# A change to a kernel

A Trainium2 kernel in Tile for eight cores. Each change is traced through the code before it is run; then its result is given, and at the end why.

## The inputs

From the reference program:

~~~python
kernel_name = 'mk_seq_preln_d1_jaxref_r8_403096'
~~~

The reference program's inputs, by name, type and shape, before any split over the cores:

~~~text
L0_attn_inputs: bfloat16 [8, 1024, 128]
L0_attn_ln_gamma: bfloat16 [128]
L0_attn_ln_beta: bfloat16 [128]
L0_attn_Wq: bfloat16 [16, 16]
L0_attn_bq: bfloat16 [16]
L0_attn_Wk: bfloat16 [16, 16]
L0_attn_bk: bfloat16 [16]
L0_attn_Wv: bfloat16 [16, 16]
L0_attn_bv: bfloat16 [16]
L0_attn_Wp: bfloat16 [16, 16]
L0_attn_u_bias: bfloat16 [8, 16]
L0_attn_v_bias: bfloat16 [8, 16]
L0_attn_Wo: bfloat16 [128, 128]
L0_attn_bo: bfloat16 [128]
L0_ffn_Wr1: bfloat16 [128, 64]
L0_ffn_br1: bfloat16 [64]
L0_ffn_ln_scale: bfloat16 [64]
L0_ffn_ln_bias: bfloat16 [64]
L0_ffn_Wr2: bfloat16 [64, 8]
L0_ffn_br2: bfloat16 [8]
L0_ffn_W1: bfloat16 [8, 128, 1024]
L0_ffn_b1: bfloat16 [8, 1024]
L0_ffn_W2: bfloat16 [8, 512, 128]
L0_ffn_b2: bfloat16 [8, 128]
~~~

## The kernel

This version passes the check below. Parts that the changes do not touch are left out, as marked.

~~~python
import math
import numpy as np
import concourse.bass as bass
import concourse.tile as tile
from concourse import mybir
BF = mybir.dt.bfloat16
F32 = mybir.dt.float32
AF = mybir.ActivationFunctionType
OP = mybir.AluOpType
AX = mybir.AxisListType
S, E, H, DH, NT = 1024, 128, 8, 16, 8
NEX, FF = 8, 512
ISC = 1.0 / math.sqrt(128.0)
NPRE = 4
BOUND2 = 64.0 * 75.0 * 75.0
def input_shard_spec():
    return {"L0_attn_inputs": (("core_a", "core_b", "hbm"), None, None)}
def _consts():
    import ml_dtypes
    bf = ml_dtypes.bfloat16
    p = np.arange(128)
    h, c = p // 16, p % 16
# ... lines 23 to 28 left out
        g, hl = divmod(h[i], 4)
# ... lines 30 to 39 left out
    M = (p[:, None] > p[None, :]).astype(float)
# ... lines 41 to 62 left out
    C = np.cos(w[:, None] * n)
    Sn = np.sin(w[:, None] * n)
    PE = np.where((p % 2 == 0)[:, None], Sn, C)[:, :1024]
    trig = np.stack([C[:, 1023::-1], Sn[:, 1023::-1], C[:, 1:1025], Sn[:, 1:1025], PE])
    return small.astype(bf), offs, trig.astype(bf), ident.astype(np.float32)
def kernel(tc, ins, outs):
    nc = tc.nc
    out = outs[0][:, :, :]
    I = {k.replace("L0_attn_", "a_").replace("L0_ffn_", "f_"): v[(slice(None),) * len(v.shape)] for k, v in ins.items()}
    V, A, G, T, SY = nc.vector, nc.scalar, nc.gpsimd, nc.tensor, nc.sync
# ... lines 73 to 75 left out
    id32_d = nc.inline_tensor(id32_np, name="cid32")
    from contextlib import ExitStack
    with ExitStack() as ctx:
        pool = ctx.enter_context(tc.sbuf_pool(name="pers", bufs=1))
        ps = ctx.enter_context(tc.psum_pool(name="ps", bufs=1))
        def sc(shape, dt=F32):
            return ps.tile(shape, dt, name="sc", tag="sc", bufs=2)
        def acc(shape, dt=F32):
            return ps.tile(shape, dt, name="acc", tag="acc", bufs=3)
        def cxt(shape, dt=F32):
            return ps.tile(shape, dt, name="cx", tag="cx", bufs=1)
        def t_(shape, dt, name):
            return pool.tile(shape, dt, name=name, tag=name)
        work = ctx.enter_context(tc.sbuf_pool(name="work", bufs=1))
        eps = t_([128, 4], F32, "eps")
        G.memset(eps[:, 0:1], 1e-10)
# ... lines 92 to 94 left out
        junk = t_([128, 8], F32, "junk")
        A.activation(out=junk[:, 0:1], in_=eps[:, 3:4], func=AF.Sqrt)
        x_sb = t_([128, NT, E], BF, "x_sb")
        xv = I["a_inputs"][0].rearrange("(h p t) e -> h p t e", h=2, p=128)
        for hf in range(2):
# ... lines 100 to 102 left out
        A.dma_start(out=cs[:, 0:256], in_=small_d[:, 0:256])
# ... lines 104 to 112 left out
        trigs = [work.tile([128, 1024], BF, name="trig%d" % i, tag="gg", bufs=4) for i in range(4)] + [t_([128, 1024], BF, "trig4")]
# ... lines 114 to 117 left out
        def con(n):
            o, w = offs[n]
            return cs[:, o:o + w]
        bvb = t_([128, 16], BF, "bvb")
        SY.dma_start(out=bvb[:], in_=I["a_bv"].partition_broadcast(128))
        bob = t_([128, 128], BF, "bob")
# ... lines 124 to 140 left out
        big = pool.tile([128, 16384 if NPRE > 2 else 8192], BF, name="w1r", tag="big", bufs=1)
# ... lines 142 to 150 left out
        def wexp(dst, i):
            G.tensor_tensor(out=dst, in0=bd3, in1=wrep[:, i, :].unsqueeze(1).broadcast_to([128, 8, 16]), op=OP.mult)
# ... lines 153 to 157 left out
        def ln_stats(src, t0, t1, st, mv):
            for t in range(t0, t1):
                V.bn_stats(out=st[:, t, :], in_=src[:, t, :])
            for t in range(t0, t1):
                V.bn_aggr(out=mv[:, t, :], in_=st[:, t, :])
# ... lines 163 to 165 left out
        zq = work.tile([128, 2048], BF, name="zq", tag="gT", bufs=3)
# ... lines 167 to 171 left out
        for hf in range(2):
# ... lines 173 to 188 left out
        A.activation(out=junk[:, 1:2], in_=r0[:, 7:8], func=AF.Exp)
# ... lines 190 to 192 left out
        V.tensor_copy(out=wpT[:], in_=wpT_ps[:])
# ... lines 194 to 196 left out
        tCA = work.tile([128, 1032], BF, name="tCA", tag="pt", bufs=8)
        tSA = work.tile([128, 1032], BF, name="tSA", tag="pt", bufs=8)
        tCB = work.tile([128, 1032], BF, name="tCB", tag="pt", bufs=8)
        tSB = work.tile([128, 1032], BF, name="tSB", tag="pt", bufs=8)
        G.memset(tCB[:, 1024:1032], 0.0)
        G.memset(tSB[:, 1024:1032], 0.0)
        QA = t_([128, 2, 1024], BF, "QA")
        QB = t_([128, 2, 1024], BF, "QB")
        K = t_([128, 2, 1032], BF, "K")
        G.memset(K[:, :, 1024:1032], 0.0)
        pbias = t_([128, 2, 2], F32, "pbias")
        def P(n, g):
            return con(n)[:, 128 * g:128 * g + 128]
        def wg(i, g):
            return wpad[:, i, 4 * g:4 * g + 4].rearrange("p h d -> p (h d)")
        H2 = [slice(0, 512), slice(512, 1024)]
        for sl in H2:
            qp = acc([128, 512])
            T.matmul(qp[:], lhsT=wbd[:, 0].rearrange("p h d -> p (h d)"), rhs=xnT[:, sl], start=True, stop=True)
            A.activation(out=qh[:, sl], in_=qp[:], func=AF.Identity, bias=colf[:, 6:7])
            ap_ = acc([128, 512])
            T.matmul(ap_[:], lhsT=wpT[:], rhs=qh[:, sl], start=True, stop=True)
            A.activation(out=a[:, sl], in_=ap_[:], func=AF.Copy)
            V.tensor_tensor(out=tCA[:, sl], in0=a[:, sl], in1=trigs[0][:, sl], op=OP.mult)
            V.tensor_tensor(out=tSA[:, sl], in0=a[:, sl], in1=trigs[1][:, sl], op=OP.mult)
        pb_ps = acc([128, 2, 2])
        for g in range(2):
            T.matmul(pb_ps[:, g, :], lhsT=P("P0", g), rhs=colb[:], start=(g == 0), stop=True, skip_group_check=True)
        V.tensor_copy(out=pbias[:], in_=pb_ps[:])
        for sl in H2:
            G.tensor_tensor(out=tSB[:, sl], in0=a[:, sl], in1=trigs[3][:, sl], op=OP.mult)
            V.tensor_tensor(out=tCB[:, sl], in0=a[:, sl], in1=trigs[2][:, sl], op=OP.mult)
        def projK(g, hf, eng=None):
            sl = H2[hf]
            kp = acc([128, 512])
            T.matmul(kp[:], lhsT=wg(1, g), rhs=xnT[:, sl], start=True, stop=False)
            T.matmul(kp[:], lhsT=P("P1", g), rhs=trigs[4][:, sl], start=False, stop=True)
            if eng is None:
                V.tensor_scalar(out=K[:, g, sl], in0=kp[:], scalar1=pbias[:, g, 1:2], scalar2=None, op0=OP.add)
            else:
                A.activation(out=K[:, g, sl], in_=kp[:], func=AF.Identity, bias=pbias[:, g, 1:2])
        def projQ(g, A_, hf, eng=None):
            sl = H2[hf]
            qp = acc([128, 512])
            rs = sl if A_ else slice(512 * hf + 1, 512 * hf + 513)
            T.matmul(qp[:], lhsT=wg(0, g), rhs=xnT[:, sl], start=True, stop=False)
            T.matmul(qp[:], lhsT=P("P1", g), rhs=(tCA if A_ else tCB)[:, rs], start=False, stop=False)
            T.matmul(qp[:], lhsT=P("P2" if A_ else "P2n", g), rhs=(tSA if A_ else tSB)[:, rs], start=False, stop=True)
            dst = (QA if A_ else QB)[:, g, sl]
            if eng is None:
                V.tensor_scalar(out=dst, in0=qp[:], scalar1=pbias[:, g, 0:1], scalar2=None, op0=OP.add)
            else:
                A.activation(out=dst, in_=qp[:], func=AF.Identity, bias=pbias[:, g, 0:1])
        for hf in range(2):
            projK(0, hf)
        for hf in range(2):
            projQ(0, False, hf, A)
        for hf in range(2):
            projQ(0, True, hf, A)
        Vt = t_([128, NT, 8, 32], BF, "Vt")
        Vs = t_([128, NT, 8, 16], BF, "Vs")
        G.memset(Vt[:], 0.0)
        G.memset(Vt[:, :, :, 16:17], 1.0)
        wv = wbd[:, 2].rearrange("p h d -> p (h d)")
        bv4 = bvb[:].unsqueeze(1).broadcast_to([128, 32, 16])
        def projV(s):
            for hf in range(2):
                vp = acc([128, 4, 128])
                for t in range(4):
                    if s == 0:
                        cl = xnT[:, 512 * hf + 128 * t:512 * hf + 128 * t + 128]
                    else:
                        cl = xnT[:, 512 * hf + t + 1:512 * hf + t + 510:4]
                    T.matmul(vp[:, t], lhsT=cl, rhs=wv, start=(t == 0), stop=True, skip_group_check=True)
                dst = Vt[:, 4 * hf:4 * hf + 4, :, 0:16] if s == 0 else Vs[:, 4 * hf:4 * hf + 4]
                V.tensor_tensor(out=dst.rearrange("p t h d -> p (t h) d"), in0=vp[:].rearrange("p t (h d) -> p (t h) d", h=8), in1=bv4, op=OP.add)
        projV(0)
        prod = t_([128, 2, 1024], BF, "prod")
        Es = t_([128, NT, 8], F32, "Es")
        xbo = t_([128, NT, 128], F32, "xbo")
        x2 = t_([128, NT, 128], F32, "x2")
        Mi = t_([128, 128], mybir.dt.int16, "Mi")
        V.tensor_copy(out=Mi[:], in_=con("M"))
        Mb = Mi[:].unsqueeze(1).broadcast_to([128, 4, 128])
        def superdiag():
            ep = acc([128, NT, 8])
            for g in range(2):
                V.tensor_tensor(out=prod[:, g], in0=QA[:, g], in1=K[:, g, 1:1025], op=OP.mult)
            for t in range(NT):
                o = 512 * (t // 4) + t % 4
                for g in range(2):
                    T.matmul(ep[:, t, 4 * g:4 * g + 4], lhsT=prod[:, g, o:o + 509:4], rhs=con("selE"), start=(t == 0 and g == 0), stop=True, skip_group_check=True)
            A.activation(out=Es[:], in_=ep[:], func=AF.Exp, scale=ISC)
            V.tensor_tensor(out=Es[:], in0=Es[:], in1=con("emask").rearrange("p (t h) -> p t h", t=NT), op=OP.mult)
            G.tensor_tensor(out=xbo[:], in0=x_sb[:], in1=bob[:].unsqueeze(1).broadcast_to([128, NT, 128]), op=OP.add)
        sqt = {}
        sqs = {}
        nrm = t_([128, 4], F32, "nrm")
        nr1 = t_([1, 4], F32, "nr1")
        flag = t_([1, 1], mybir.dt.int32, "flag")
        def bound_sq(i):
            src = [a[:, 0:1024], QA[:, 0], QA[:, 1], K[:, 0, 0:1024], K[:, 1, 0:1024]][i]
            if i % 2 == 0:
                sqt[i // 2] = work.tile([128, 2048], BF, name="sq", tag="gT", bufs=3)
            sqs[i] = sqt[i // 2][:, 1024 * (i % 2):1024 * (i % 2) + 1024]
            V.tensor_tensor(out=sqs[i], in0=src, in1=src, op=OP.mult)
        def bound_max():
            bp = acc([128, 3, 8, 8])
            for t in range(NT):
                for i in range(5):
                    o = ((i + 1) // 2, 4 * ((i + 1) % 2)) if i else (0, 0)
                    w = 4 if i else 8
                    T.matmul(bp[:, o[0], t, o[1]:o[1] + w], lhsT=sqs[i][:, 128 * t:128 * t + 128], rhs=con("selE") if i else con("sel8"),
                             start=(t == 0 and i == 0), stop=True, skip_group_check=True)
            V.tensor_reduce(out=nrm[:, 0:3], in_=bp[:].rearrange("p i t h -> p i (t h)"), op=OP.max, axis=AX.X)
            np_ = acc([1, 3, 128])
            for i in range(3):
                T.transpose(np_[:, i], nrm[:, i:i + 1], id32[:])
            V.tensor_reduce(out=nr1[:, 0:3], in_=np_[:], op=OP.max, axis=AX.X)
            V.tensor_tensor(out=nr1[:, 1:2], in0=nr1[:, 1:2], in1=nr1[:, 2:3], op=OP.mult)
            V.scalar_tensor_tensor(out=nr1[:, 3:4], in0=nr1[:, 0:1], scalar=8.0, in1=nr1[:, 1:2], op0=OP.mult, op1=OP.add)
            V.tensor_scalar(out=flag[:], in0=nr1[:, 3:4], scalar1=BOUND2, scalar2=None, op0=OP.is_le)
        w1p = t_([128, NEX, 2 * FF], BF, "w1p")
        def prep_w1(e, j):
            wp_ = acc([128, 512])
            T.matmul(wp_[:], lhsT=con("Mp"), rhs=w1[:, e, 512 * j:512 * j + 512], start=True, stop=True)
            V.tensor_copy(out=w1p[:, e, 512 * j:512 * j + 512], in_=wp_[:])
            if j == 1:
                SY.dma_start(out=w1p[0:1, e], in_=I["f_b1"][e:e + 1, :])
        def segs_of(qf, kt):
            d = kt - 4 * qf
            if 0 <= d < 4:
                sg = []
                if d > 0:
                    sg.append((QB, 0, 0, 128 * d))
                if d < 3:
                    sg.append((QA, 128 * d, 128 * (d + 1), 512 - 128 * (d + 1)))
                return sg, 384
            return [(QA if d < 0 else QB, 0, 0, 512)], 512
        pts = {}
        def score_item(qf, g, kt, pr):
            q0 = 512 * qf
            segs, n = segs_of(qf, kt)
            sp = sc([128, 2, 512])
            for si, (Qx, po, qo, w) in enumerate(segs):
                for j in range(2):
                    hl = 2 * pr + j
                    rr = slice(32 * hl, 32 * hl + 32)
                    T.matmul(sp[:, j, po:po + w], lhsT=K[rr, g, 128 * kt:128 * kt + 128], rhs=Qx[rr, g, q0 + qo:q0 + qo + w],
                             start=(si == 0), stop=True, skip_group_check=True)
            pt_ = work.tile([128, 1032], BF, name="pt", tag="pt", bufs=8)
            pt = pt_[:, 0:1024].rearrange("p (j q) -> p j q", j=2)
            A.activation(out=pt[:, :, 0:n], in_=sp[:, :, 0:n], func=AF.Exp, scale=ISC)
            qc = 128 * kt - 1 - q0
            if 0 <= qc < 512:
                V.memset(pt[0:1, :, qc:qc + 1], 0.0)
            pts[qf, g, kt, 2 * pr] = pt[:, 0]
            pts[qf, g, kt, 2 * pr + 1] = pt[:, 1]
        def diag_item(qf, g, hl):
            q0 = 512 * qf
            rr = slice(32 * hl, 32 * hl + 32)
            sb_ = acc([128, 4, 128])
            sa_ = acc([128, 4, 128])
            for tl, Qx in ((sb_, QB), (sa_, QA)):
                for t in range(4):
                    tt = slice(q0 + 128 * t, q0 + 128 * t + 128)
                    T.matmul(tl[:, t], lhsT=K[rr, g, tt], rhs=Qx[rr, g, tt], start=(t == 0), stop=True, skip_group_check=True)
            V.copy_predicated(out=sa_[:], mask=Mb, data=sb_[:])
            pt = work.tile([128, 4, 128], BF, name="ptd", tag="ptd", bufs=8)
            A.activation(out=pt[:], in_=sa_[:], func=AF.Exp, scale=ISC)
            G.affine_select(out=pt[:], in_=pt[:], pattern=[[0, 4], [-1, 128]], compare_op=OP.not_equal, fill=0.0, base=-1, channel_multiplier=1)
            pts[qf, g, "d", hl] = pt[:].rearrange("p t q -> p (t q)")
        cxs = {}
        cTs = {}
        def pv(qf, g, u, first, last):
            if first:
                cxs[qf, g] = cxt([128, 512])
            cx = cxs[qf, g]
            if u == "d":
                sgl = [(4 * qf + t, 128 * t, 128 * t, 128) for t in range(4)]
            else:
                sgl = [(u, po, qo, w) for (_, po, qo, w) in segs_of(qf, u)[0]]
            for si, (kt, po, qo, w) in enumerate(sgl):
                for hl in range(4):
                    T.matmul(cx[32 * hl:32 * hl + 32, qo:qo + w], lhsT=Vt[:, kt, 4 * g + hl, :], rhs=pts[qf, g, u, hl][:, po:po + w],
                             start=(first and si == 0), stop=last, skip_group_check=True)
            if last:
                if g == 0:
                    cTs[qf] = work.tile([128, 2, 512], BF, name="cT", tag="cT", bufs=2)
                V.tensor_copy(out=cTs[qf][:, g], in_=cx[:])
        cnT = [t_([128, 4, 128], BF, "cnT%d" % i) for i in range(2)]
        def post_a(qf):
            cT = cTs[qf]
            ts = slice(4 * qf, 4 * qf + 4)
            ctp = acc([128, 4, 8, 32], BF)
            for t in range(4):
                for g in range(2):
                    T.transpose(ctp[:, t, 4 * g:4 * g + 4].rearrange("p h d -> p (h d)"), cT[:, g, t:t + 509:4], ident)
            den = work.tile([128, 4, 8], F32, name="den", tag="den", bufs=2)
            V.tensor_tensor(out=den[:], in0=ctp[:, :, :, 16], in1=Es[:, ts], op=OP.add)
            V.reciprocal(out=den[:], in_=den[:])
            ev = work.tile([128, 4, 8, 16], F32, name="ev", tag="ev", bufs=2)
            G.tensor_tensor(out=ev[:].rearrange("p t h d -> p (t h) d"), in0=Vs[:, ts].rearrange("p t h d -> p (t h) d"),
                            in1=Es[:, ts].rearrange("p t h -> p (t h)").unsqueeze(2).broadcast_to([128, 32, 16]), op=OP.mult)
            V.tensor_tensor(out=ev[:].rearrange("p t h d -> p (t h) d"), in0=ctp[:, :, :, 0:16].rearrange("p t h d -> p (t h) d"),
                            in1=ev[:].rearrange("p t h d -> p (t h) d"), op=OP.add)
            cn = work.tile([128, 4, 128], BF, name="cn", tag="cn", bufs=2)
            V.tensor_tensor(out=cn[:].rearrange("p t (h d) -> p (t h) d", h=8), in0=ev[:].rearrange("p t h d -> p (t h) d"),
                            in1=den[:].rearrange("p t h -> p (t h)").unsqueeze(2).broadcast_to([128, 32, 16]), op=OP.mult)
            cnp = acc([128, 4, 128], BF)
            for t in range(4):
                T.transpose(cnp[:, t], cn[:, t], ident)
            V.tensor_copy(out=cnT[qf][:], in_=cnp[:])
# ... lines 410 to 412 left out
        V.tensor_copy(out=wr1f[:], in_=wr1[:])
        wr2 = t_([128, 2, 8], F32, "wr2")
        G.memset(wr2[:], 0.0)
        for i in range(2):
            V.tensor_scalar(out=wr2[64 * i:64 * i + 64, i], in0=wr2b[64 * i:64 * i + 64, :], scalar1=0.5, scalar2=None, op0=OP.mult)
        zT1 = [t_([128, 512], BF, "zT1_%d" % i) for i in range(2)]
        wTs = [t_([8, 512], BF, "wTs_%d" % i) for i in range(2)]
        R = {}
        def rt(n, shape, dt=F32):
            return work.tile(shape, dt, name=n, tag=n, bufs=1)
        def rsqrt4(dst, src, e):
            V.tensor_scalar(out=dst, in0=src, scalar1=e, scalar2=None, op0=OP.add)
            G.tensor_tensor(out=dst, in0=dst, in1=mhalf[:, 0:4], op=OP.pow)
        def post_b(hf):
            ts = slice(4 * hf, 4 * hf + 4)
            op_ = acc([128, 4, 128])
            for t in range(4):
                T.matmul(op_[:, t], lhsT=cnT[hf][:, t], rhs=wo[:], start=(t == 0), stop=True, skip_group_check=True)
            V.tensor_tensor(out=x2[:, ts], in0=op_[:], in1=xbo[:, ts], op=OP.add)
        def rbb(i):
            return rb[:, i, :].unsqueeze(1).broadcast_to([128, 4, 64])
        def router(hf):
            st2, mv2, r2 = rt("st2", [128, 4, 6]), rt("mv2", [128, 4, 2]), rt("r2", [128, 4])
            z2 = rt("z2", [128, 4, 128])
            xh = x2[:, 4 * hf:4 * hf + 4]
            ln_stats(xh, 0, 4, st2, mv2)
            rsqrt4(r2[:], mv2[:, :, 1], 1e-5)
            for t in range(4):
                V.tensor_scalar(out=z2[:, t], in0=xh[:, t], scalar1=mv2[:, t, 0:1], scalar2=r2[:, t:t + 1], op0=OP.subtract, op1=OP.mult)
            zp = acc([128, 4, 128])
            for t in range(4):
                T.transpose(zp[:, t], z2[:, t], id32[:])
            zf = rt("zf", [128, 4, 128])
            V.tensor_copy(out=zf[:], in_=zp[:])
            V.tensor_copy(out=zT1[hf][:], in_=zf[:].rearrange("p a b -> p (a b)"))
            G.memset(zT1[hf][0:1, :], 1.0)
            hp = acc([128, 4, 64])
            for t in range(4):
                T.matmul(hp[:, t], lhsT=zf[:, t], rhs=wr1f[:], start=(t == 0), stop=True, skip_group_check=True)
            hs = rt("hs", [128, 4, 64])
            V.tensor_tensor(out=hs[:], in0=hp[:], in1=rbb(0), op=OP.add)
            st3, mv3, r3 = rt("st3", [128, 4, 6]), rt("mv3", [128, 4, 2]), rt("r3", [128, 4])
            ln_stats(hs, 0, 4, st3, mv3)
            rsqrt4(r3[:], mv3[:, :, 1], 1e-6)
            for t in range(4):
                V.tensor_scalar(out=hs[:, t], in0=hs[:, t], scalar1=mv3[:, t, 0:1], scalar2=r3[:, t:t + 1], op0=OP.subtract, op1=OP.mult)
            V.tensor_tensor(out=hs[:], in0=hs[:], in1=rbb(1), op=OP.mult)
            V.tensor_tensor(out=hs[:], in0=hs[:], in1=rbb(2), op=OP.add)
            h3 = rt("h3", [128, 4, 64])
            V.tensor_tensor(out=h3[:], in0=hs[:], in1=hs[:], op=OP.mult)
            V.tensor_scalar(out=h3[:], in0=h3[:], scalar1=0.7978845608028654 * 0.044715, scalar2=0.7978845608028654, op0=OP.mult, op1=OP.add)
            V.tensor_tensor(out=h3[:], in0=h3[:], in1=hs[:], op=OP.mult)
            A.activation(out=h3[:], in_=h3[:], func=AF.Tanh)
            V.scalar_tensor_tensor(out=hs[:], in0=h3[:], scalar=1.0, in1=hs[:], op0=OP.add, op1=OP.mult)
            gp = acc([128, 2, 128])
            for t in range(2):
                T.transpose(gp[:, t], hs[:, 2 * t:2 * t + 2].rearrange("p a b -> p (a b)"), id32[:])
            gTr = rt("gTr", [128, 2, 128])
            V.tensor_copy(out=gTr[:], in_=gp[:])
            lp = acc([128, 4, 8])
            for t in range(2):
                T.matmul(lp[:, 2 * t:2 * t + 2], lhsT=gTr[:, t], rhs=wr2[:], start=(t == 0), stop=True, skip_group_check=True)
            lg, top = rt("lg", [128, 4, 8]), rt("top", [128, 4, 8])
            V.tensor_tensor(out=lg[:], in0=lp[:], in1=br2b[:].unsqueeze(1).broadcast_to([128, 4, 8]), op=OP.add)
            for t in range(4):
                V.max(out=top[:, t], in_=lg[:, t])
            dm = rt("dm", [128, 4, 2])
            V.tensor_tensor(out=dm[:, :, 0], in0=top[:, :, 0], in1=top[:, :, 1], op=OP.subtract)
            A.activation(out=dm[:, :, 0], in_=dm[:, :, 0], func=AF.Tanh, scale=0.5)
            V.tensor_scalar(out=dm[:, :, 1], in0=dm[:, :, 0], scalar1=-0.5, scalar2=0.5, op0=OP.mult, op1=OP.add)
            V.tensor_scalar(out=dm[:, :, 0], in0=dm[:, :, 0], scalar1=0.5, scalar2=0.5, op0=OP.mult, op1=OP.add)
            m1, m2 = rt("m1", [128, 4, 8]), rt("m2", [128, 4, 8])
            for m, k in ((m1, 0), (m2, 1)):
                V.tensor_tensor(out=m[:], in0=lg[:], in1=top[:, :, k:k + 1].broadcast_to([128, 4, 8]), op=OP.is_equal)
                V.tensor_tensor(out=m[:], in0=m[:], in1=dm[:, :, k:k + 1].broadcast_to([128, 4, 8]), op=OP.mult)
            V.tensor_tensor(out=m1[:], in0=m1[:], in1=m2[:], op=OP.add)
            wp_ = acc([8, 4, 128])
            for t in range(4):
                T.transpose(wp_[:, t], m1[:, t], id32[:])
            V.tensor_copy(out=wTs[hf][:], in_=wp_[:].rearrange("p a b -> p (a b)"))
        ze = {}
        def gate(hf, e):
            bp = acc([128, 512])
            T.matmul(bp[:], lhsT=con("oneh")[0:8, 128 * e:128 * e + 128], rhs=wTs[hf][:], start=True, stop=True)
            z = work.tile([128, 512], BF, name="ze", tag="ze", bufs=3)
            V.tensor_tensor(out=z[:], in0=bp[:], in1=zT1[hf][:], op=OP.mult)
            ze[hf, e] = z
        hxt = pool.tile([128, 16384 if NPRE > 2 else 8192], BF, name="hx", tag="big", bufs=1)
        hx = hxt[:, 0:4096 * NPRE].rearrange("p (e j c q) -> p e j c q", e=NPRE, j=2, c=4)
        def pre(e, j, c):
            if j == 0 and c == 0:
                gate(0, e)
            xp = acc([128, 512])
            T.matmul(xp[:], lhsT=w1p[:, e, 512 * j + 128 * c:512 * j + 128 * c + 128], rhs=(zT1[0] if j else ze[0, e])[:], start=True, stop=True)
            V.tensor_copy(out=hx[:, e, j, c], in_=xp[:])
        ys = {}
        def second(hf, e, gT, cs_):
            yp = ys[hf]
            for t in range(4):
                for c in cs_:
                    T.matmul(yp[:, t], lhsT=gT[:, c, 128 * t:128 * t + 128], rhs=w2[:, e, c], start=False, stop=(e == NEX - 1 and c == 3), skip_group_check=True)
        def begin(hf):
            ys[hf] = cxt([128, 4, 128])
            for t in range(4):
                T.matmul(ys[hf][:, t], lhsT=wTs[hf][:, 128 * t:128 * t + 128], rhs=b2s[:], start=(t == 0), stop=False, skip_group_check=True)
        def gtile():
            return work.tile([128, 2048], BF, name="gT", tag="gT", bufs=3)[:].rearrange("p (c q) -> p c q", c=4)
        def expert_pre(e):
            gT = gtile()
            for cc in range(2):
                gg = work.tile([128, 1024], BF, name="gg", tag="gg", bufs=4)[:].rearrange("p (c q) -> p c q", c=2)
                A.activation(out=gg, in_=hx[:, e, 1, 2 * cc:2 * cc + 2], func=AF.Gelu_apprx_tanh)
                V.tensor_tensor(out=gT[:, 2 * cc:2 * cc + 2], in0=gg, in1=hx[:, e, 0, 2 * cc:2 * cc + 2], op=OP.mult)
            second(0, e, gT, range(4))
        def expert(hf, e):
# ... lines 528 to 530 left out
            for cc in range(2):
# ... lines 532 to 535 left out
                gg = work.tile([128, 1024], BF, name="gg", tag="gg", bufs=4)[:].rearrange("p (c q) -> p c q", c=2)
# ... lines 537 to 545 left out
        def finish(hf):
            sl = slice(512 * hf, 512 * hf + 512)
            V.tensor_tensor(out=mine[:, sl].rearrange("p (t e) -> p t e", t=4), in0=ys[hf][:], in1=x2[:, 4 * hf:4 * hf + 4], op=OP.add)
            with tc.collective(replica_groups=[list(range(8))], shared_outs=[every[hf][:]], sems=1) as cc:
                (recv,) = cc.sems
                cc.remote_dma_broadcast_einops(every[hf][:], mine[:, sl], remote_sem=recv, repeat="R p f -> S p R f")
                cc.wait_inc(recv, 16, acquire=[every[hf][:]])
            SY.dma_start(out=out.rearrange("r (h p t) e -> h p r (t e)", h=2, p=128)[hf], in_=every[hf][:])
        units = []
        for qf in range(2):
            for g in range(2):
                kts = [4, 5, 6, 7, 0, 1, 2, 3] if qf == 0 else [0, 1, 2, 3, 4, 5, 6, 7]
                for i, kt in enumerate(kts):
                    units.append((qf, g, kt, i))
        fill = {}
        def at(step, f, *args):
            fill.setdefault(step, []).append((f, args))
        at(2, projV, 1)
        for i, (f, args) in enumerate([(projK, ()), (projQ, (False,)), (projQ, (True,))]):
            for hf in range(2):
                at(i + 1, f, 1, *args, hf)
        for i in range(5):
            at(4 + i, bound_sq, i)
        at(6, superdiag)
        at(9, bound_max)
        for i in range(16):
            at(4 + (i * 12) // 16, prep_w1, i // 2, i % 2)
        S1 = 18
        at(S1, post_a, 0)
        at(S1, post_b, 0)
        at(S1 + 1, router, 0)
        npi = NPRE * 8
        for i in range(npi):
            e, r = divmod(i, 8)
            at(S1 + 3 + (i * 11) // max(npi, 1), pre, e, r // 4, r % 4)
        pend = []
        for n, (qf, g, kt, i) in enumerate(units):
            score_item(qf, g, kt, 0)
            fl = fill.pop(n, [])
            if 2 <= i < 6:
                diag_item(qf, g, i - 2)
            elif fl:
                f, args = fl.pop(0)
                f(*args)
            score_item(qf, g, kt, 1)
            pend.append((qf, g, kt, i == 0, False))
            if i == 6:
                pend.append((qf, g, "d", False, False))
            if i == 7:
                pend[-1] = (qf, g, kt, False, True)
            while len(pend) > 2:
                pv(*pend.pop(0))
            for f, args in fl:
                f(*args)
        while pend:
            pv(*pend.pop(0))
        assert not fill
        post_a(1)
        rv = nc.values_load(flag[0:1, 0:1], min_val=0, max_val=1)
        with tc.If(rv < 1):
            MM = hxt[:, 0:2048].bitcast(mybir.dt.int16)
            DD = hxt[:, 2048:4096].bitcast(mybir.dt.int16)
            G.memset(MM, 1)
            G.memset(DD, 0)
            G.affine_select(out=MM, in_=MM, pattern=[[1, 2048]], compare_op=OP.is_gt, fill=0, base=-1024, channel_multiplier=-1)
            G.affine_select(out=DD, in_=DD, pattern=[[1, 2048]], compare_op=OP.not_equal, fill=1, base=-1025, channel_multiplier=-1)
            cnn = hxt[:, 4096:5120].rearrange("p (t e) -> p t e", t=NT)
            for qt in range(NT):
                qs = slice(128 * qt, 128 * qt + 128)
                ms = slice(1024 - 128 * qt, 2048 - 128 * qt)
                cc8 = work.tile([128, 8], F32, name="cc8", tag="cc8", bufs=2)
# ... lines 617 to 620 left out
                for h in range(H):
# ... lines 622 to 627 left out
                    sS = work.tile([128, 2048], BF, name="sS", tag="gT", bufs=3)[:].bitcast(F32)
# ... lines 629 to 631 left out
                    mx = work.tile([128, 2], F32, name="mx", tag="mx", bufs=2)
# ... lines 633 to 638 left out
                    for kt in range(8):
                        T.transpose(pp[:, kt], pb[:, 128 * kt:128 * kt + 128], ident)
                    pT = hxt[:, 6144:7168].rearrange("p (k q) -> p k q", k=8)
                    V.tensor_copy(out=pT, in_=pp[:])
                    co = acc([128, 16])
                    for kt in range(8):
                        T.matmul(co[:], lhsT=pT[:, kt], rhs=Vt[:, kt, h, 0:16], start=(kt == 0), stop=(kt == 7))
                    V.tensor_scalar(out=cnn[:, qt, 16 * h:16 * h + 16], in0=co[:], scalar1=mx[:, 1:2], scalar2=None, op0=OP.mult)
            for hf in range(2):
                cp2 = acc([128, 512], BF)
                for t in range(4):
                    T.transpose(cp2[:, 128 * t:128 * t + 128], cnn[:, 4 * hf + t], ident)
                V.tensor_copy(out=cnT[hf][:], in_=cp2[:].rearrange("e (p t) -> e t p", t=4))
            post_b(0)
            router(0)
            for e in range(NPRE):
                for r in range(8):
                    pre(e, r // 4, r % 4)
        A.activation(out=junk[0:1, 3:4], in_=cnT[1][0:1, 0, 0:1], func=AF.Gelu_apprx_tanh)
        post_b(1)
        begin(0)
        for e in range(NPRE):
            expert_pre(e)
            if e == 0:
                router(1)
        prev = None
        todo = [(0, e) for e in range(NPRE, NEX)] + [(1, e) for e in range(NEX)]
        if NPRE == 0:
            router(1)
        for hf, e in todo:
            gT = expert(hf, e)
# ... lines 670 to 678 left out
~~~

## The check

Each version is built for the chip and then run in the instruction-level simulator with its race detector on. The run must end, and the outputs must be finite and agree with the reference within bounds. A version can fail by a data race, a semaphore race, a deadlock, NaN or inf, wrong values, a read of memory that it has not written, or a refusal by the build. The simulator fills memory that was never written with NaN and refuses most reads of bytes that still belong to an earlier tile. Tile gives a tile its slot at its first write; tiles of one tag take their slots in the order in which the code first writes them, while other ready work may be reordered; a deadlock over slots is found when the kernel is built.

## Change 1, to the kernel above

~~~diff
--- before.py
+++ after.py
@@ -81,7 +81,9 @@
         def sc(shape, dt=F32):
             return ps.tile(shape, dt, name="sc", tag="sc", bufs=2)
         def acc(shape, dt=F32):
-            return ps.tile(shape, dt, name="acc", tag="acc", bufs=3)
+            return ps.tile(shape, dt, name="acc", tag="acc", bufs=2)
+        def dgt(shape, dt=F32):
+            return ps.tile(shape, dt, name="dg", tag="dg", bufs=1)
         def cxt(shape, dt=F32):
             return ps.tile(shape, dt, name="cx", tag="cx", bufs=1)
         def t_(shape, dt, name):
@@ -224,7 +226,7 @@
             T.matmul(pb_ps[:, g, :], lhsT=P("P0", g), rhs=colb[:], start=(g == 0), stop=True, skip_group_check=True)
         V.tensor_copy(out=pbias[:], in_=pb_ps[:])
         for sl in H2:
-            G.tensor_tensor(out=tSB[:, sl], in0=a[:, sl], in1=trigs[3][:, sl], op=OP.mult)
+            V.tensor_tensor(out=tSB[:, sl], in0=a[:, sl], in1=trigs[3][:, sl], op=OP.mult)
             V.tensor_tensor(out=tCB[:, sl], in0=a[:, sl], in1=trigs[2][:, sl], op=OP.mult)
         def projK(g, hf, eng=None):
             sl = H2[hf]
@@ -259,8 +261,8 @@
         G.memset(Vt[:, :, :, 16:17], 1.0)
         wv = wbd[:, 2].rearrange("p h d -> p (h d)")
         bv4 = bvb[:].unsqueeze(1).broadcast_to([128, 32, 16])
-        def projV(s):
-            for hf in range(2):
+        def projV(s, hfs=(0, 1)):
+            for hf in hfs:
                 vp = acc([128, 4, 128])
                 for t in range(4):
                     if s == 0:
@@ -278,17 +280,20 @@
         Mi = t_([128, 128], mybir.dt.int16, "Mi")
         V.tensor_copy(out=Mi[:], in_=con("M"))
         Mb = Mi[:].unsqueeze(1).broadcast_to([128, 4, 128])
-        def superdiag():
+        sdp = {}
+        G.tensor_tensor(out=xbo[:], in0=x_sb[:], in1=bob[:].unsqueeze(1).broadcast_to([128, NT, 128]), op=OP.add)
+        def sd_prod(g):
+            V.tensor_tensor(out=prod[:, g], in0=QA[:, g], in1=K[:, g, 1:1025], op=OP.mult)
+        def sd_mm():
             ep = acc([128, NT, 8])
-            for g in range(2):
-                V.tensor_tensor(out=prod[:, g], in0=QA[:, g], in1=K[:, g, 1:1025], op=OP.mult)
+            sdp[0] = ep
             for t in range(NT):
                 o = 512 * (t // 4) + t % 4
                 for g in range(2):
                     T.matmul(ep[:, t, 4 * g:4 * g + 4], lhsT=prod[:, g, o:o + 509:4], rhs=con("selE"), start=(t == 0 and g == 0), stop=True, skip_group_check=True)
             A.activation(out=Es[:], in_=ep[:], func=AF.Exp, scale=ISC)
+        def sd_mask():
             V.tensor_tensor(out=Es[:], in0=Es[:], in1=con("emask").rearrange("p (t h) -> p t h", t=NT), op=OP.mult)
-            G.tensor_tensor(out=xbo[:], in0=x_sb[:], in1=bob[:].unsqueeze(1).broadcast_to([128, NT, 128]), op=OP.add)
         sqt = {}
         sqs = {}
         nrm = t_([128, 4], F32, "nrm")
@@ -300,7 +305,8 @@
                 sqt[i // 2] = work.tile([128, 2048], BF, name="sq", tag="gT", bufs=3)
             sqs[i] = sqt[i // 2][:, 1024 * (i % 2):1024 * (i % 2) + 1024]
             V.tensor_tensor(out=sqs[i], in0=src, in1=src, op=OP.mult)
-        def bound_max():
+        bps = {}
+        def bound_mm():
             bp = acc([128, 3, 8, 8])
             for t in range(NT):
                 for i in range(5):
@@ -309,6 +315,7 @@
                     T.matmul(bp[:, o[0], t, o[1]:o[1] + w], lhsT=sqs[i][:, 128 * t:128 * t + 128], rhs=con("selE") if i else con("sel8"),
                              start=(t == 0 and i == 0), stop=True, skip_group_check=True)
             V.tensor_reduce(out=nrm[:, 0:3], in_=bp[:].rearrange("p i t h -> p i (t h)"), op=OP.max, axis=AX.X)
+        def bound_fin():
             np_ = acc([1, 3, 128])
             for i in range(3):
                 T.transpose(np_[:, i], nrm[:, i:i + 1], id32[:])
@@ -349,21 +356,24 @@
             A.activation(out=pt[:, :, 0:n], in_=sp[:, :, 0:n], func=AF.Exp, scale=ISC)
             qc = 128 * kt - 1 - q0
             if 0 <= qc < 512:
-                V.memset(pt[0:1, :, qc:qc + 1], 0.0)
+                G.memset(pt[0:1, :, qc:qc + 1], 0.0)
             pts[qf, g, kt, 2 * pr] = pt[:, 0]
             pts[qf, g, kt, 2 * pr + 1] = pt[:, 1]
-        def diag_item(qf, g, hl):
+        dgs = {}
+        def diag_mm(qf, g, hl):
             q0 = 512 * qf
             rr = slice(32 * hl, 32 * hl + 32)
             sb_ = acc([128, 4, 128])
-            sa_ = acc([128, 4, 128])
+            sa_ = dgt([128, 4, 128])
             for tl, Qx in ((sb_, QB), (sa_, QA)):
                 for t in range(4):
                     tt = slice(q0 + 128 * t, q0 + 128 * t + 128)
                     T.matmul(tl[:, t], lhsT=K[rr, g, tt], rhs=Qx[rr, g, tt], start=(t == 0), stop=True, skip_group_check=True)
             V.copy_predicated(out=sa_[:], mask=Mb, data=sb_[:])
+            dgs[qf, g, hl] = sa_
+        def diag_exp(qf, g, hl):
             pt = work.tile([128, 4, 128], BF, name="ptd", tag="ptd", bufs=8)
-            A.activation(out=pt[:], in_=sa_[:], func=AF.Exp, scale=ISC)
+            A.activation(out=pt[:], in_=dgs[qf, g, hl][:], func=AF.Exp, scale=ISC)
             G.affine_select(out=pt[:], in_=pt[:], pattern=[[0, 4], [-1, 128]], compare_op=OP.not_equal, fill=0.0, base=-1, channel_multiplier=1)
             pts[qf, g, "d", hl] = pt[:].rearrange("p t q -> p (t q)")
         cxs = {}
@@ -386,8 +396,14 @@
                 V.tensor_copy(out=cTs[qf][:, g], in_=cx[:])
         cnT = [t_([128, 4, 128], BF, "cnT%d" % i) for i in range(2)]
         def post_a(qf):
+            for _ in post_ag(qf):
+                pass
+        def post_ag(qf):
             cT = cTs[qf]
             ts = slice(4 * qf, 4 * qf + 4)
+            ev = work.tile([128, 4, 8, 16], F32, name="ev", tag="ev", bufs=2)
+            G.tensor_tensor(out=ev[:].rearrange("p t h d -> p (t h) d"), in0=Vs[:, ts].rearrange("p t h d -> p (t h) d"),
+                            in1=Es[:, ts].rearrange("p t h -> p (t h)").unsqueeze(2).broadcast_to([128, 32, 16]), op=OP.mult)
             ctp = acc([128, 4, 8, 32], BF)
             for t in range(4):
                 for g in range(2):
@@ -395,14 +411,13 @@
             den = work.tile([128, 4, 8], F32, name="den", tag="den", bufs=2)
             V.tensor_tensor(out=den[:], in0=ctp[:, :, :, 16], in1=Es[:, ts], op=OP.add)
             V.reciprocal(out=den[:], in_=den[:])
-            ev = work.tile([128, 4, 8, 16], F32, name="ev", tag="ev", bufs=2)
-            G.tensor_tensor(out=ev[:].rearrange("p t h d -> p (t h) d"), in0=Vs[:, ts].rearrange("p t h d -> p (t h) d"),
-                            in1=Es[:, ts].rearrange("p t h -> p (t h)").unsqueeze(2).broadcast_to([128, 32, 16]), op=OP.mult)
+            yield
             V.tensor_tensor(out=ev[:].rearrange("p t h d -> p (t h) d"), in0=ctp[:, :, :, 0:16].rearrange("p t h d -> p (t h) d"),
                             in1=ev[:].rearrange("p t h d -> p (t h) d"), op=OP.add)
             cn = work.tile([128, 4, 128], BF, name="cn", tag="cn", bufs=2)
             V.tensor_tensor(out=cn[:].rearrange("p t (h d) -> p (t h) d", h=8), in0=ev[:].rearrange("p t h d -> p (t h) d"),
                             in1=den[:].rearrange("p t h -> p (t h)").unsqueeze(2).broadcast_to([128, 32, 16]), op=OP.mult)
+            yield
             cnp = acc([128, 4, 128], BF)
             for t in range(4):
                 T.transpose(cnp[:, t], cn[:, t], ident)
@@ -432,13 +447,18 @@
         def rbb(i):
             return rb[:, i, :].unsqueeze(1).broadcast_to([128, 4, 64])
         def router(hf):
+            for _ in router_g(hf):
+                pass
+        def router_g(hf):
             st2, mv2, r2 = rt("st2", [128, 4, 6]), rt("mv2", [128, 4, 2]), rt("r2", [128, 4])
             z2 = rt("z2", [128, 4, 128])
             xh = x2[:, 4 * hf:4 * hf + 4]
             ln_stats(xh, 0, 4, st2, mv2)
             rsqrt4(r2[:], mv2[:, :, 1], 1e-5)
+            yield
             for t in range(4):
                 V.tensor_scalar(out=z2[:, t], in0=xh[:, t], scalar1=mv2[:, t, 0:1], scalar2=r2[:, t:t + 1], op0=OP.subtract, op1=OP.mult)
+            yield
             zp = acc([128, 4, 128])
             for t in range(4):
                 T.transpose(zp[:, t], z2[:, t], id32[:])
@@ -446,6 +466,7 @@
             V.tensor_copy(out=zf[:], in_=zp[:])
             V.tensor_copy(out=zT1[hf][:], in_=zf[:].rearrange("p a b -> p (a b)"))
             G.memset(zT1[hf][0:1, :], 1.0)
+            yield
             hp = acc([128, 4, 64])
             for t in range(4):
                 T.matmul(hp[:, t], lhsT=zf[:, t], rhs=wr1f[:], start=(t == 0), stop=True, skip_group_check=True)
@@ -454,6 +475,7 @@
             st3, mv3, r3 = rt("st3", [128, 4, 6]), rt("mv3", [128, 4, 2]), rt("r3", [128, 4])
             ln_stats(hs, 0, 4, st3, mv3)
             rsqrt4(r3[:], mv3[:, :, 1], 1e-6)
+            yield
             for t in range(4):
                 V.tensor_scalar(out=hs[:, t], in0=hs[:, t], scalar1=mv3[:, t, 0:1], scalar2=r3[:, t:t + 1], op0=OP.subtract, op1=OP.mult)
             V.tensor_tensor(out=hs[:], in0=hs[:], in1=rbb(1), op=OP.mult)
@@ -462,13 +484,17 @@
             V.tensor_tensor(out=h3[:], in0=hs[:], in1=hs[:], op=OP.mult)
             V.tensor_scalar(out=h3[:], in0=h3[:], scalar1=0.7978845608028654 * 0.044715, scalar2=0.7978845608028654, op0=OP.mult, op1=OP.add)
             V.tensor_tensor(out=h3[:], in0=h3[:], in1=hs[:], op=OP.mult)
+            yield
             A.activation(out=h3[:], in_=h3[:], func=AF.Tanh)
+            yield
             V.scalar_tensor_tensor(out=hs[:], in0=h3[:], scalar=1.0, in1=hs[:], op0=OP.add, op1=OP.mult)
+            yield
             gp = acc([128, 2, 128])
             for t in range(2):
                 T.transpose(gp[:, t], hs[:, 2 * t:2 * t + 2].rearrange("p a b -> p (a b)"), id32[:])
             gTr = rt("gTr", [128, 2, 128])
             V.tensor_copy(out=gTr[:], in_=gp[:])
+            yield
             lp = acc([128, 4, 8])
             for t in range(2):
                 T.matmul(lp[:, 2 * t:2 * t + 2], lhsT=gTr[:, t], rhs=wr2[:], start=(t == 0), stop=True, skip_group_check=True)
@@ -478,7 +504,9 @@
                 V.max(out=top[:, t], in_=lg[:, t])
             dm = rt("dm", [128, 4, 2])
             V.tensor_tensor(out=dm[:, :, 0], in0=top[:, :, 0], in1=top[:, :, 1], op=OP.subtract)
+            yield
             A.activation(out=dm[:, :, 0], in_=dm[:, :, 0], func=AF.Tanh, scale=0.5)
+            yield
             V.tensor_scalar(out=dm[:, :, 1], in0=dm[:, :, 0], scalar1=-0.5, scalar2=0.5, op0=OP.mult, op1=OP.add)
             V.tensor_scalar(out=dm[:, :, 0], in0=dm[:, :, 0], scalar1=0.5, scalar2=0.5, op0=OP.mult, op1=OP.add)
             m1, m2 = rt("m1", [128, 4, 8]), rt("m2", [128, 4, 8])
@@ -486,6 +514,7 @@
                 V.tensor_tensor(out=m[:], in0=lg[:], in1=top[:, :, k:k + 1].broadcast_to([128, 4, 8]), op=OP.is_equal)
                 V.tensor_tensor(out=m[:], in0=m[:], in1=dm[:, :, k:k + 1].broadcast_to([128, 4, 8]), op=OP.mult)
             V.tensor_tensor(out=m1[:], in0=m1[:], in1=m2[:], op=OP.add)
+            yield
             wp_ = acc([8, 4, 128])
             for t in range(4):
                 T.transpose(wp_[:, t], m1[:, t], id32[:])
@@ -500,7 +529,7 @@
         hxt = pool.tile([128, 16384 if NPRE > 2 else 8192], BF, name="hx", tag="big", bufs=1)
         hx = hxt[:, 0:4096 * NPRE].rearrange("p (e j c q) -> p e j c q", e=NPRE, j=2, c=4)
         def pre(e, j, c):
-            if j == 0 and c == 0:
+            if j == 0 and (0, e) not in ze:
                 gate(0, e)
             xp = acc([128, 512])
             T.matmul(xp[:], lhsT=w1p[:, e, 512 * j + 128 * c:512 * j + 128 * c + 128], rhs=(zT1[0] if j else ze[0, e])[:], start=True, stop=True)
@@ -557,49 +586,70 @@
                 kts = [4, 5, 6, 7, 0, 1, 2, 3] if qf == 0 else [0, 1, 2, 3, 4, 5, 6, 7]
                 for i, kt in enumerate(kts):
                     units.append((qf, g, kt, i))
-        fill = {}
-        def at(step, f, *args):
-            fill.setdefault(step, []).append((f, args))
-        at(2, projV, 1)
-        for i, (f, args) in enumerate([(projK, ()), (projQ, (False,)), (projQ, (True,))]):
-            for hf in range(2):
-                at(i + 1, f, 1, *args, hf)
-        for i in range(5):
-            at(4 + i, bound_sq, i)
-        at(6, superdiag)
-        at(9, bound_max)
-        for i in range(16):
-            at(4 + (i * 12) // 16, prep_w1, i // 2, i % 2)
-        S1 = 18
-        at(S1, post_a, 0)
-        at(S1, post_b, 0)
-        at(S1 + 1, router, 0)
-        npi = NPRE * 8
-        for i in range(npi):
-            e, r = divmod(i, 8)
-            at(S1 + 3 + (i * 11) // max(npi, 1), pre, e, r // 4, r % 4)
-        pend = []
-        for n, (qf, g, kt, i) in enumerate(units):
-            score_item(qf, g, kt, 0)
-            fl = fill.pop(n, [])
-            if 2 <= i < 6:
-                diag_item(qf, g, i - 2)
-            elif fl:
-                f, args = fl.pop(0)
-                f(*args)
-            score_item(qf, g, kt, 1)
-            pend.append((qf, g, kt, i == 0, False))
-            if i == 6:
-                pend.append((qf, g, "d", False, False))
-            if i == 7:
-                pend[-1] = (qf, g, kt, False, True)
-            while len(pend) > 2:
+        with tc.manual_schedule():
+            half0 = []
+            for f, args in [(projK, ()), (projQ, (False,)), (projQ, (True,))]:
+                for hf in range(2):
+                    half0.append((f, (1,) + args + (hf,)))
+            w1l = [(prep_w1, (i // 2, i % 2)) for i in range(16)]
+            oth = [(projV, (1, (0,))), (projV, (1, (1,))), (sd_prod, (0,)), (sd_prod, (1,)), (sd_mm, ()), (sd_mask, ())]
+            oth += [(bound_sq, (i,)) for i in range(5)] + [(bound_mm, ()), (bound_fin, ())]
+            while w1l or oth:
+                if w1l:
+                    half0.append(w1l.pop(0))
+                if oth:
+                    half0.append(oth.pop(0))
+            pre_l = [(e, 1, c) for e in range(NPRE) for c in range(4)] + [(e, 0, c) for e in range(NPRE) for c in range(4)]
+            def stage0():
+                yield from post_ag(0)
+                post_b(0)
+                yield
+                yield from router_g(0)
+            chain = None
+            zready = wready = False
+            steps = 0
+            pend = []
+            dlast = None
+            n0 = len(half0)
+            for n, (qf, g, kt, i) in enumerate(units):
+                score_item(qf, g, kt, 0)
+                if dlast is not None:
+                    diag_exp(*dlast)
+                    dlast = None
+                while len(pend) > 2:
+                    pv(*pend.pop(0))
+                if n == 18:
+                    chain = stage0()
+                if chain is not None and next(chain, "end") == "end":
+                    chain = None
+                    wready = True
+                score_item(qf, g, kt, 1)
+                pend.append((qf, g, kt, i == 0, False))
+                if i % 2 == 0:
+                    diag_mm(qf, g, i // 2)
+                    dlast = (qf, g, i // 2)
+                if i == 7:
+                    pend.insert(len(pend) - 1, (qf, g, "d", False, False))
+                    pend[-1] = (qf, g, kt, False, True)
+                if chain is not None:
+                    steps += 1
+                    if next(chain, "end") == "end":
+                        chain = None
+                        wready = True
+                if n < 16:
+                    for _ in range(-(-len(half0) // (16 - n)) if n >= 4 else 2):
+                        if half0:
+                            f, args = half0.pop(0)
+                            f(*args)
+                elif n >= 18 + 4:
+                    for _ in range(-(-len(pre_l) // (32 - n))):
+                        if pre_l and (pre_l[0][1] == 1 or wready):
+                            pre(*pre_l.pop(0))
+            while pend:
                 pv(*pend.pop(0))
-            for f, args in fl:
-                f(*args)
-        while pend:
-            pv(*pend.pop(0))
-        assert not fill
+            for a_ in pre_l:
+                pre(*a_)
+            assert not half0 and chain is None, (len(half0), chain)
         post_a(1)
         rv = nc.values_load(flag[0:1, 0:1], min_val=0, max_val=1)
         with tc.If(rv < 1):
@@ -652,6 +702,7 @@
             post_b(0)
             router(0)
             for e in range(NPRE):
+                ze.pop((0, e))
                 for r in range(8):
                     pre(e, r // 4, r % 4)
         A.activation(out=junk[0:1, 3:4], in_=cnT[1][0:1, 0, 0:1], func=AF.Gelu_apprx_tanh)
~~~

### Trace

1. The diff, hunk by hunk.
   - Tag `acc` drops from 3 to 2 slots; new tag `dg` has 1.
   - `tSB` multiply moves from G to V.
   - `projV` takes `hfs`.
   - `superdiag` is split into `sd_prod`, `sd_mm` and `sd_mask`; the `xbo` add moves earlier.
   - `bound_max` becomes `bound_mm` and `bound_fin`.
   - The `pt` memset moves from V to G.
   - `diag_item` becomes `diag_mm` (tile `sa_` in `dg`) and `diag_exp`.
   - `post_a` and `router` become generators; `ev` is computed earlier.
   - `pre` gates on `(0, e) not in ze`.
   - The unit loop is rewritten under `tc.manual_schedule()`.
   - The If branch gains `ze.pop((0, e))`.

2. PSUM space. `sc([128, 2, 512])` in F32 is 4096 B, two banks, times 2 slots = 4. `acc` takes 2, `dg` 1, `cx` 1. The sum is 8 of 8; before it was 4 + 3 + 1. It fits. `ctp` as BF is 4·8·32·2 = 2048 B, one bank.

3. Engine legality. V reads `a` and `trigs[3]`, both in SBUF from partition 0, so they start in the same quadrant. `G.memset(pt[0:1, ...])` writes SBUF; the Trainium skill's PSUM page bars GpSimd only from PSUM. The moved `xbo` add has SBUF operands. `copy_predicated` still writes `sa_` with `sb_` in another slot, hence another bank.

4. With slot order following code order, does any slot wait depend on an instruction emitted later? That could deadlock if the block fixes the order of issue. First `dg`: `diag_mm` runs at i = 0, 2, 4, 6 and sets `dlast`. The next unit calls `diag_exp(*dlast)` after its first `score_item`. So the read at i = 1, 3, 5, 7 precedes the next write at i = 2, 4, 6 and the next group's 0. One slot suffices.

5. Tag `pt`, 8 slots. Four belong to `tCA`, `tSA`, `tCB` and `tSB`; the first writes in code are the G memsets of `tCB` and `tSB`, then `tCA` and `tSA`. Units 0 and 1 take the other four. Unit 2 needs two more slots, before any `pv` has run (pend first reaches 3 after unit 2). Have the readers of two trig products been emitted? `half0` gives 2 items per unit for n < 4: unit 0 both `projK`, unit 1 both `projQ` False (the last readers of `tCB`, `tSB`), unit 2 both `projQ` True (the last of `tCA`, `tSA`). So unit 2 gets the slots of `tCB`, `tSB`, and unit 3 those of `tCA`, `tSA`. Unit 4 takes unit 0's first tile, whose `pv` was emitted in unit 3 between the two scores. Each wait looks backward.

6. `pt`, steady state. A unit starts with pend of 3, six live tiles; the first score makes 7, the pop drops to 2 entries, the second score makes 6. After i = 7 pend is [i5, i6, d, i7], still six `pt` tiles. `ptd` has 8 slots with 4 used per group, and "d" is consumed early in the next group. No overflow.

7. Does `pv` for "d" find its keys? The exp for hl = 3 is emitted in unit i = 7 before "d" enters pend. The order i7 last, with `last=True`, holds after the insert, and the first item is kt 4 or kt 0, a single 512-wide segment, so every column is started.

8. `cTs[0]` at n = 18. After unit 15 pend is [13, 14, d, 15]. Unit 16 pops 13 and 14; unit 17 pops d; unit 18 pops 15 with `last`, copying `cx` into `cTs[0][:, 1]`. This pop stands above `if n == 18: chain = stage0()`. The transposes therefore read written data. `cx` passes to group (1, 0) at unit 19, after that copy.

9. `acc` with 2 slots across yields. Only `ctp` crosses one: it is written at the first next of n = 18 and read after the yield by the `ev` add. In between, `diag_mm` (i = 2) takes one `acc` for `sb_`, which is read at once. Two slots hold both. `zp`, `hp`, `gp`, `lp`, `wp_`, `cnp`, `bp` and `np_` are read before the next yield or return.

10. `zready` is never used, so `pre` with j = 1 is guarded only by `n >= 18 + 4`. Could `zT1[0]` be unwritten? Chain steps: n = 18 does 1 and 2; n = 19 does 3 (`cnp`, `post_b`) and 4 (statistics); n = 20 does 5 (`z2`) and 6, which writes `zT1[0]` and its row of ones. That is two units ahead of n = 22.

11. `wTs[0]`: 2 + 1 + 11 = 14 yields, so the 15th next ends the chain, at the first call of n = 25. The `pre_l` counts are 4, 4, 3, 3, 3 for n = 22 to 26, so 14 items are done by n = 25 and the first j = 0 item (index 16) comes in unit 26 with `wready` set. At n = 31 the divisor is 1 and the list empties; `chain is None` holds.

12. `half0`: 6 + 16 + 13 = 35; 8 leave in units 0 to 3, the remaining 27 by n = 15, where the divisor is 1. Hence `prep_w1` is finished before `hx` takes the sole "big" slot at n = 22, and `Vs` and `Es` are written before `post_ag(0)` reads them at n = 18. `sd_prod` follows the g = 1 projections in the list; `sd_mask` follows `sd_mm`; `bound_mm` follows all five `bound_sq`.

13. `gT`: `zq` plus three `sq` tiles in 3 slots; the third waits for `zq`, whose printed definition lies in the earlier normalisation, with partly omitted readers. All `sq` readers are in `bound_mm`, before `gtile`. `ze`, 3 slots: j = 0 runs expert by expert, so one is live at a time.

14. The If branch: all four keys exist in `ze`, since every j = 0 item ran. After the pop, `pre(e, 0, 0)` regates and c = 1 to 3 skip it, as in the old branch. `a_` does not overwrite `a`, and `hf`, `g`, `i` are rebound as the old loop did.

15. Values: `xbo`, `ev`, `Es` and `flag` have unchanged formulas. `ev` is written by G, then updated in place by V, ordered by Tile's tracking. `score_item` writes each j in its own bank, so differing row tiles do not share one.

16. Weighing. `_consts` and `expert` are partly out of sight, and how `manual_schedule` works is not printed; the verdict rests on the order shown. The riskiest access is the j = 1 `pre` reading `zT1[0]` without a flag, closed by `elif n >= 18 + 4` against the write at n = 20; next is the `pt` reuse in units 2 and 3, closed by two `half0` items per unit. No fault is found, so the forecast is a pass.

Verdict before the run: it passes the check (chance of passing: 86 in 100).

### Result

The version passed the check.

## Why change 1 passed

A near version deadlocked:

~~~text
concourse.bass_interp.DeadlockException: Deadlock detected!
Tile ze_1515 (needed by I-1516, InstTensorTensor from kernel.py::527) is waiting for a slot of tag 'ze' (without tag= or offset=, a tile's tag is its name) of pool 'work' (bufs=3); all of that tag's slots are held by ze_1370, ze_1429, ze_1468.
If the tiles on a line above must be live at the same time, raise bufs= for their tag or give some of them another tag.
Core 0, ins I-1518, InstMatmult from kernel.py::535 deadlocked waiting for instruction I-1516, InstTensorTensor from kernel.py::527 to complete in instruction I-1518
[cut]
~~~

From that version to this one:

~~~diff
--- before.py
+++ after.py
@@ -703,4 +703,5 @@
             router(0)
             for e in range(NPRE):
+                ze.pop((0, e))
                 for r in range(8):
                     pre(e, r // 4, r % 4)
~~~

The easiest place to break is the changed gate test in `pre`, `if j == 0 and (0, e) not in ze:`. The unit loop makes four `ze` tiles, for e = 0 to 3, and the If branch calls `pre` again for the same four. `ze.pop((0, e))` empties the key, so the branch calls `gate(0, e)` and gets a fresh tile. Each main-path tile then has its last reader among its own four j = 0 matmuls, before the next gate, and three slots are enough.

The near version differs only by that line. Its keys stay in `ze`, so the branch's matmuls would read the main-path tiles, which then stay live until the branch. Four tiles are then needed at once with `bufs=3`. The message shows this: `ze_1515` waits while `ze_1370`, `ze_1429` and `ze_1468` hold all slots; likely these are e = 3 and e = 0, 1, 2. The fourth gate's multiply, I-1516, cannot get a slot, and matmul I-1518 waits for it.

The message does not state the rule that a `ze` tile, written once and then only read, keeps its slot until its last reader in code order, but the rule fits the message, the slot count and the outcomes with and without the pop. The kernel before the change regated on `if j == 0 and c == 0:`. Had slots sufficed, the branch would have used a product of the earlier `wTs[0]` and `zT1[0]` (not run).

On a chip. No chip run of this version is shown, and a pass in the simulator leaves that open.

The trace in hindsight. The forecast was right. Step 14 decided the case: it saw that the pop makes the branch gate again. Step 13's "one is live at a time" gives the slot count, but that count depends on the pop; the trace did not join the two or name the slots that a kept key would hold, and step 16 ranked two other accesses as riskiest. The recounts agree: 8 banks, 35 items in `half0`, 14 yields, item 16 in unit 26. Step 13 on `zq` rested on partly left-out lines, and step 16 left `manual_schedule` and `expert` open; the run settles those for the checker only.

To carry over. When a helper that made a tile on every call is changed to reuse one from a dictionary, look for a later second pass over the same keys, such as an If branch: count the tiles it keeps live against `bufs=`, and check that its inputs were not recomputed.
